# Patch-embedding convolutions, one attention block, and gated expert feed-forward layers

A Trainium2 kernel in raw Bass, and a series of changes to it. Each change is traced through the code, then its result is given.

The tensor engine runs the convolutional steps listed in `STEPS` into numbered PSUM units, and the scalar engine evicts them while the vector engine adds depthwise taps and fusions. Attention and the main feed-forward then run over eight groups `g`, software-pipelined: the tensor, scalar, vector and GpSimd engines each run a `body` for a group while earlier and later groups are in flight. A tail computes the class-token gate in bank 0, the last feed-forward group in banks 6 and 7, and five small experts in banks 0 to 5. Buffers such as `HIDT`, `HE`, `GT`, `EU` and `ER` are written by one or more engines and read by another or by the same one. Counting semaphores order the engines' accesses; each wait names the total that the increments must have reached.

## The inputs

The reference program's inputs, by name, type and shape:

~~~text
x: float32 [32, 3, 112, 112]
cls_tok: float32 [1, 1, 192]
L0_tok_pl_w: float32 [192, 3, 16, 16]
L0_tok_pl_b: float32 [192]
L0_tok_pl_dw: float32 [192, 1, 3, 3]
L0_tok_pl_pw: float32 [192, 192, 1, 1]
L0_tok_pl_pwb: float32 [192]
L0_tok_pg_w1: float32 [192, 768, 1, 1]
L0_tok_pg_b1: float32 [192]
L0_tok_pg_dw: float32 [192, 1, 3, 3]
L0_tok_pg_pw: float32 [192, 192, 1, 1]
L0_tok_pg_pwb: float32 [192]
L0_tok_pg_w2: float32 [192, 192, 1, 1]
L0_tok_pg_b2: float32 [192]
L0_tok_alpha: float32 [1, 192, 1, 1]
L0_tok_f1_dw: float32 [192, 1, 3, 3]
L0_tok_f1_pw: float32 [192, 192, 1, 1]
L0_tok_f1_pwb: float32 [192]
L0_tok_f2_dw: float32 [192, 1, 3, 3]
L0_tok_f2_pw: float32 [192, 192, 1, 1]
L0_tok_f2_pwb: float32 [192]
L0_tok_f3_dw: float32 [192, 1, 3, 3]
L0_tok_f3_pw: float32 [192, 192, 1, 1]
L0_tok_f3_pwb: float32 [192]
L0_tok_ln_g: float32 [192]
L0_tok_ln_b: float32 [192]
L0_tok_cls: float32 [1, 1, 192]
L0_attn_w_qkv: float32 [192, 576]
L0_attn_w_out: float32 [192, 192]
L0_ffn_moe0_W1: float32 [192, 768]
L0_ffn_moe0_b1: float32 [768]
L0_ffn_moe0_W2: float32 [768, 192]
L0_ffn_moe0_b2: float32 [192]
L0_ffn_A1_W: float32 [5, 192, 768]
L0_ffn_A1_b: float32 [5, 768]
L0_ffn_A2_W: float32 [5, 768, 192]
L0_ffn_A2_b: float32 [5, 192]
L0_ffn_G_W: float32 [6, 192, 2]
L0_ffn_mids: int32 [64]
~~~

## The kernel

This version passes the check below. Parts that the changes do not touch are left out, as marked.

~~~python
from contextlib import ExitStack
import numpy as np
import concourse.bass as bass
from concourse import mybir
from concourse.alu_op_type import AluOpType as ALU
F32 = mybir.dt.float32
ACT = mybir.ActivationFunctionType
AXX = mybir.AxisListType.X
B, CIN, IMG, PATCH, D = 32, 3, 112, 16, 192
G = IMG // PATCH
NTOK = G * G
S = NTOK + 2
PIX = PATCH * PATCH
KPIX = CIN * PIX
KC = KPIX // 128
DA, DB = 128, D - 128
NCH, CI = 4, 8
CT = NTOK * CI
NPAIR = NCH // 2
HD = D // 2
NH, DH = 12, 16
HP = NH // 2
NG, GI = 8, 4
NT = B // 2
ROWS = 64
NMAIN = S - 6
HID = 768
HC = HID // 128
NCLS, NEXP = 6, 5
SCALE = float(D) ** -0.5
EPS = 1e-5
VEC = {}
# ... lines 33 to 41 left out
NVEC = _at + HC + NEXP * HC
LAYERS = ("loc", "g", "w2", "f1", "f2", "f3")
LW = 2 * D + 128
def vit_tower(nc, x, plw, w1k, had, pww, vec, bcw, cst, wqk, wout, mw1, mw2, a1, a2, gw, out_main, out_cls, h2x):
    ctx = ExitStack()
    with ctx:
        def sb(name, cols, parts=128):
            return ctx.enter_context(nc.sbuf_tensor(name, [parts, cols], F32))
        def sem(name):
            return ctx.enter_context(nc.semaphore(name))
# ... lines 52 to 64 left out
        WQK = sb("WQK", 2 * 2 * D, HD)
        WOUT = sb("WOUT", 2 * D, HD)
        PW = sb("PW", len(LAYERS) * LW)
        V = sb("V", NVEC)
        BC = sb("BC", 7 * D)
        CST = sb("CST", 128 + HP + 1)
        GW = sb("GW", 2 * NCLS * 2, HD)
        X = xreg[:, :].rearrange("p (c k n) -> p c k n", c=NCH, k=KC)
        WE = wereg[:, 0:KC * 2 * D].rearrange("p (k n) -> p k n", k=KC)
        W1K = hadreg[:, 0:CIN * 2 * D].rearrange("p (h c o) -> p h c o", h=2, c=CIN)
        HAD = hadreg[:, CIN * 2 * D:CIN * 2 * D + 2 * PIX].rearrange("p (h x) -> p h x", h=2)
        GA = gelreg[:, :].rearrange("p (b c n) -> p b c n", b=2, c=NCH)
        DWA = dwreg[:, :].rearrange("p (b c n) -> p b c n", b=2, c=NCH)
        GM = mixreg[:, 0:NCH * CT].rearrange("p (c n) -> p c n", c=NCH)
        DWM = mixreg[:, NCH * CT:2 * NCH * CT].rearrange("p (c n) -> p c n", c=NCH)
        def six(reg, i=0):
            return reg[:, i * 6 * CT:(i + 1) * 6 * CT].rearrange("p (u n) -> p u n", u=6)
        LOC, LM = six(locreg, 0), six(locreg, 1)
# ... lines 83 to 85 left out
        DG = xreg[:, 0:3 * 9 * 128].rearrange("p (f t n) -> p f t n", f=3, t=9)
# ... lines 87 to 89 left out
        BD = wereg[0:HD, :].rearrange("p (k i h j) -> p k i h j", k=2, i=GI, h=HP)
        QT = hadreg[0:HD, 0:2 * GI * ROWS].rearrange("p (k i j) -> p k i j", k=2, i=GI)
        KT2 = hadreg[0:HD, 2 * GI * ROWS:6 * GI * ROWS].rearrange("p (m d j) -> p m d j", m=2 * GI, d=2)
        T3 = gelreg[:, 0:NT * D]
        H = dwreg[:, 0:NT * D]
        H2 = mixreg[:, 0:NT * D]
        H2B = H
        HE = [g2reg[:, i * HC * 2 * HD:(i + 1) * HC * 2 * HD].rearrange("p (c r n) -> p c r n", c=HC, r=2)
              for i in range(2)]
        low = locreg[:, 6 * CT:12 * CT]
        HIDT = low[:, 0:HC * GI * ROWS].rearrange("p (c i j) -> p c i j", c=HC, i=GI)
        KV = low[:, HC * GI * ROWS:HC * GI * ROWS + GI * 2 * HP * 17].rearrange("p (i h d) -> p i h d", i=GI, d=17)
        P = g2reg[:, 0:2 * NH * ROWS].rearrange("p (u h j) -> p u h j", u=2, h=NH)
        PT = g2reg[:, 2 * NH * ROWS:2 * NH * ROWS + HP * 128].rearrange("p (a i) -> p a i", a=HP)
        XT = sb("XT", 2 * GI * S, HD)
        X2T = sb("X2T", 2 * GI * ROWS, HD)
        TOK = sb("TOK", 2 * 2 * 3 * B, HD)
        OTOK = sb("OTOK", D)
        OT = sb("OT", 2 * 128, HD)
        HC2 = sb("HC2", 2 * D, 96)
        EU = sb("EU", 4 * D, 96)
        ER = sb("ER", 4 * D, 96)
        GT = sb("GT", 64, 96)
        ST = sb("ST", 3 * 2 * 6)
        MV = sb("MV", 3 * 2 * 2)
        VE = sb("VE", 3 * 2)
        RS = sb("RS", 4 * 2)
        MX = sb("MX", 2 * NH)
        RD = sb("RD", NH)
        TH = sb("TH", 10)
        NEG = sb("NEG", 1)
        NIL = sb("NIL", 2)
        TOKv = TOK[:, :].rearrange("p (k r a n) -> p k r a n", k=2, r=2, a=3)
        IDN = CST[:, 0:128]
        HMASK = CST[0:HD, 128:128 + HP]
        PMASK = CST[:, 128 + HP:128 + HP + 1]
        BF3, LNG, LNB, MB2, EB3, EB4, EBK = (BC[:, i * D:(i + 1) * D] for i in range(7))
        def v(name, i=0):
            return V[:, VEC[name][0] + i:VEC[name][0] + i + 1]
        PSUM = ctx.enter_context(nc.psum_tensor("PSUM", [128, 8, 512], F32))
# ... lines 130 to 167 left out
        STEPS = [("w", 0), ("e", 0), ("e", 1), ("e", 2), ("e", 3), ("loc", 0), ("g", 0), ("w2", 0),
                 ("loc", 1), ("g", 1), ("w2", 1), ("f1", 0), ("p1", 1), ("f1", 1), ("p2", 0), ("f2", 0),
                 ("p2", 1), ("f2", 1), ("p3", 0), ("f3", 0), ("p3", 1), ("f3", 1)]
        UNITS = {"w": 4, "e": 3, "loc": 3, "g": 3, "w2": 3, "f1": 3, "f2": 3, "f3": 4, "p1": 1, "p2": 1, "p3": 1}
# ... lines 172 to 175 left out
        NUNITS = _n
        LAST = first_unit[STEPS[-1]]
        LAST_BANKS = (6, 7, 6, 7)
        DW = [("dw", 0), ("dw", 1), ("dw", 2), ("dw", 3), ("f1", 0), ("f1", 1), ("f2", 0), ("f2", 1), ("f3", 0), ("f3", 1)]
        dw_at = {b: i for i, b in enumerate(DW)}
        def on_pe(b):
            return ("p" + b[0][1:], b[1]) in STEPS
        def batch_units(b):
            kind, i = b
            if kind == "dw":
                return [(GA[:, 0, i, :], DWA[:, 0, i, :], "dw_loc"), (GA[:, 1, i, :], DWA[:, 1, i, :], "dw_g"),
                        (GM[:, i, :], DWM[:, i, :], "dw_mixed")]
            units = (2 * i, 2 * i + 1) if on_pe(b) else (2 * i, 2 * i + 1, 4 + i)
            return [(CUR[:, u, :], TAP[:, u, :], kind + ("_P" if u >= 4 else "_A")) for u in units]
        def centres_done(b):
            return sum(len(batch_units(c)) for c in DW[:dw_at[b] + 1])
        def taps_done(b):
            return 8 * centres_done(b)
        SHIFTS = [(dy, dx) for dy in (-1, 0, 1) for dx in (-1, 0, 1) if (dy, dx) != (0, 0)]
# ... lines 195 to 200 left out
        def units_of_pair(i):
            return (2 * i, 2 * i + 1, 4 + i)
        def bank_of(n):
            return n % 8 if n < LAST else LAST_BANKS[n - LAST]
        def bank(n, cols, parts=slice(0, 128)):
            return PSUM[parts, bank_of(n), 0:cols]
        def times(g, k, c=0):
            return k * g + c
        def wait(eng, s, value):
            if not isinstance(value, int) or value > 0:
                eng.wait_ge(s, value)
        @block.sync
        def _(sp):
            sp.dma_start(HAD, had).then_inc(ld_had, 16)
            sp.dma_start(W1K, w1k).then_inc(ld_had, 16)
            sp.dma_start(WE[:, :, 0:DA], plw[:, :, 0:DA]).then_inc(ld_plw, 16)
            sp.dma_start(WE[:, :, 2 * DA:2 * DA + DB], plw[:, :, DA:D]).then_inc(ld_plw, 16)
            sp.dma_start(X[:, 0, :, :], x[:, 0, :, :]).then_inc(ld_x[0], 16)
            sp.dma_start(V[:, :], vec).then_inc(ld_vec, 16)
            for c in range(1, NCH):
                sp.dma_start(X[:, c, :, :], x[:, c, :, :]).then_inc(ld_x[c], 16)
            sp.dma_start(PW[:, :], pww).then_inc(ld_pw, 16)
            sp.dma_start(CST[:, :], cst).then_inc(ld_cst, 16)
            sp.dma_start(BC[:, :], bcw).then_inc(ld_bc, 16)
            sp.dma_start(WQK[:, :], wqk).then_inc(ld_attn, 16)
            sp.dma_start(WOUT[:, :], wout).then_inc(ld_attn, 16)
            sp.dma_start(MW1[:, :], mw1).then_inc(ld_moe, 16)
            sp.dma_start(MW2[:, :], mw2).then_inc(ld_moe, 16)
            sp.dma_start(A2[:, :], a2).then_inc(ld_a2, 16)
            sp.dma_start(GW[:, :], gw).then_inc(ld_gw, 16)
            sp.wait_ge(acc_done, first_unit[("p3", NPAIR - 1)] + 1)
            sp.dma_start(A1[:, :, :, :], a1).then_inc(ld_a1, 16)
            def store(g):
                wait(sp, y_ready, times(g, 1, 1))
                sp.dma_start(out_main[:, bass.ds(times(g, 2 * D), 2 * D)], Y).then_inc(y_free, 16)
            with sp.Fori(0, NG - 1) as g:
                store(g)
            sp.wait_ge(h2_ready, NT)
            for e in range(2):
                sp.dma_start(h2x[:, e, :, :], H2[ROWS * e + NMAIN:ROWS * e + S, :].rearrange("p (t c) -> p t c", c=D)).then_inc(h2x_stored, 16)
            sp.wait_ge(h2x_stored, 32)
            for a in range(3):
                for r in range(2):
                    row = (2 * a + r - 2) % NCLS
                    sp.dma_start(HC2[B * a:B * a + B, r * D:(r + 1) * D], h2x[row, :, :, :].rearrange("e t c -> (e t) c")).then_inc(hc_loaded, 16)
            store(NG - 1)
            sp.wait_ge(e_mix, 8)
            sp.dma_start(out_cls, ER[:, 2 * D:4 * D]).then_inc(cls_stored, 16)
            sp.wait_ge(cls_stored, 16)
            sp.wait_ge(y_free, 16 * (NG + 1))
        @block.tensor
        def _(pe):
            def mm(out, lhsT, rhs, start, stop):
                return nc.tensor.matmul(out, lhsT, rhs, start=start, stop=stop)
            def free_bank(n):
                if 8 <= n < LAST:
                    pe.wait_ge(acc_read, n - 7)
                elif n >= LAST + 2:
                    pe.wait_ge(acc_read, n - 1)
            def haar_weights():
                pe.wait_ge(ld_had, 32)
# ... lines 262 to 266 left out
            def embed(c):
# ... lines 268 to 271 left out
                for j, w0 in enumerate((0, DA, 2 * DA)):
                    if c == 0 and j == 1:
                        pe.wait_ge(acc_read, 4)
                    free_bank(n + j)
                    for k in range(KC):
                        last = mm(bank(n + j, CT), WE[:, k, w0:w0 + 128], X[:, c, k, :], k == 0, k == KC - 1)
                    last.then_inc(acc_done, 1)
            def pointwise(layer, i):
# ... lines 280 to 282 left out
                if layer in ("loc", "g"):
                    pe.wait_ge(tap, taps_done(("dw", 2 * i + 1)))
                    b = ("loc", "g").index(layer)
                    half = slice(DB * b, DB * b + DB)
                    a_in = [DWA[:, b, 2 * i + j, :] for j in range(2)]
                    b_in = [(half, DWM[half, 2 * i + j, :]) for j in range(2)]
                else:
                    if layer == "w2":
                        pe.wait_ge(acc_read, first_unit[("g", i)] + 3)
                        src = G2
                    else:
                        pe.wait_ge(tap, taps_done((layer, i)))
                        if on_pe((layer, i)):
                            pe.wait_ge(acc_read, first_unit[("p" + layer[1], i)] + 1)
                        src = TAP
                    a_in = [src[:, 2 * i + j, :] for j in range(2)]
                    b_in = [(slice(DB * j, DB * j + DB), src[DB * j:DB * j + DB, 4 + i, :]) for j in range(2)]
                for j in range(2):
                    free_bank(n + j)
                    half, rhs = b_in[j]
                    mm(bank(n + j, CT), wa[:, 0:DA], a_in[j], True, False)
                    mm(bank(n + j, CT), wb[half, 0:DA], rhs, False, True).then_inc(acc_done, 1)
                free_bank(n + 2)
                outs = [PSUM[DB * j:DB * j + DB, bank_of(n + 2), 0:CT] for j in range(2)]
# ... lines 307 to 317 left out
            def depthwise(layer, i):
# ... lines 319 to 321 left out
                if layer == 2:
                    pe.wait_ge(acc_read, first_unit[("f1", i)] + 3)
                else:
                    pe.wait_ge(fused, nfused[("w2" if layer == 1 else "f2", i)])
                src, acc = CUR[:, 4 + i, :], bank(n, CT)
                mm(acc, DG[:, layer - 1, 4, :], src, True, False)
# ... lines 328 to 331 left out
            def f3_tiles(i, q):
# ... lines 333 to 336 left out
                pe.wait_ge(d3_ready, 2 * i + q // 2 + 1)
                pe.wait_ge(acc_read, first_unit[("p3", i)] + 1)
                for u in range(2):
                    t = 8 * i + 2 * q + u
# ... lines 341 to 360 left out
            for st in STEPS[:-1]:
                step(*st)
            def halves(n, cols):
                return PSUM[0:HD, n, 0:2 * cols].rearrange("p (k n) -> p k n", k=2)
            def transpose_in(src, n):
# ... lines 366 to 376 left out
            def t2(g):
                wait(pe, xn2_ready, times(g, 2, 2))
                transpose_in(XN2, 0).then_inc(t2_done, 1)
# ... lines 380 to 441 left out
            def project(g, u):
# ... lines 443 to 447 left out
                last.then_inc(proj_done, 1)
            def ffn_up(g, j):
                if j == 0:
                    wait(pe, x2_ready, times(g, 1, 1))
                    wait(pe, gelu_done, times(g, 3))
                elif j == 1:
                    wait(pe, y_ready, times(g, 1))
                else:
                    wait(pe, gelu_done, times(g, 3, 1))
                x2 = X2T[:, :].rearrange("p (k i j) -> p k i j", k=2, i=GI)
                for c in (2 * j, 2 * j + 1):
                    for k in range(2):
                        last = mm(PSUM[:, 6 + j % 2, (c % 2) * GI * NMAIN:(c % 2 + 1) * GI * NMAIN],
                                  MW1[:, k * HID + c * 128:k * HID + (c + 1) * 128], x2[:, k, :, 0:NMAIN],
                                  k == 0, k == 1)
                last.then_inc(f1_done, 1)
            def ffn_down(g, u):
                if u == 0:
                    wait(pe, gelu_done, times(g, 3, 3))
                for c in range(HC):
                    last = mm(PSUM[:, 7, u * D:(u + 1) * D], HIDT[:, c, 2 * u:2 * u + 2, :],
                              MW2[:, c * D:(c + 1) * D], c == 0, c == HC - 1)
                if u == 1:
                    last.then_inc(f2_done, 1)
            def body(g, ahead, ffn, down):
                scores(g, 0)
                if ahead:
                    t1(g + 1)
                if down:
                    ffn_down(g - 2, 1)
                if ffn:
                    t2(g - 1)
                else:
                    f3_tiles(NPAIR - 1, 0)
                scores(g, 1)
                if ahead:
                    q_or_k(g + 1, 0)
                if ffn:
                    ffn_up(g - 1, 0)
                    ffn_up(g - 1, 1)
                else:
                    f3_tiles(NPAIR - 1, 1)
                transpose_probs(g, 0)
                if ahead:
                    q_or_k(g + 1, 1)
                attend(g, 0, ahead)
                transpose_probs(g, 1)
                if ffn:
                    ffn_up(g - 1, 2)
                else:
                    f3_tiles(NPAIR - 1, 2)
                transpose_out(g, 0, ahead)
                attend(g, 1, ahead)
                if ahead:
                    kt(g + 1)
                project(g, 0)
                transpose_out(g, 1, ahead)
                if ffn:
                    ffn_down(g - 1, 0)
                else:
                    f3_tiles(NPAIR - 1, 3)
                project(g, 1)
            pe.wait_ge(ld_cst, 16)
            pe.wait_ge(ld_attn, 32)
            pe.wait_ge(ld_moe, 32)
            pe.wait_ge(acc_read, LAST)
            t1(0)
            q_or_k(0, 0)
            q_or_k(0, 1)
            kt(0)
            pe.wait_ge(pads_zero, 2)
            body(0, True, False, False)
            pe.wait_ge(acc_read, NUNITS)
            body(1, True, True, False)
            with pe.Fori(2, NG - 1) as g:
                body(g, True, True, True)
            body(NG - 1, False, True, True)
            ffn_down(NG - 2, 1)
            t2(NG - 1)
            pe.wait_ge(tok_ready, NG)
            pe.wait_ge(ld_gw, 16)
            gwv = GW[:, :].rearrange("p (k r a n) -> p k r a n", k=2, r=2, a=3)
            for r in range(2):
                for a in range(3):
                    for k in range(2):
                        last = mm(PSUM[B * a:B * a + B, 0, 2 * r:2 * r + 2], TOKv[:, k, r, a, :], gwv[:, k, r, a, :],
                                  k == 0, k == 1)
            last.then_inc(gate_done, 1)
            for j in range(3):
                ffn_up(NG - 1, j)
            pe.wait_ge(ld_a1, 16)
            for n, (a, c0, c1) in enumerate(((0, 0, 6), (1, 0, 6), (2, 0, 6), (3, 0, 3), (3, 3, 6), (4, 0, 3), (4, 3, 6))):
                w = 64 if a < 3 else 96
                nb = 1 + n if n < 5 else n - 4
                if n >= 5:
                    pe.wait_ge(e1_read, n - 4)
                for c in range(c0, c1):
                    for k in range(2):
                        rhs = TOKv[:, k, :, a, :] if a < 3 else TOKv[:, k, a - 3, :, :]
                        last = mm(PSUM[:, nb, (c - c0) * w:(c - c0 + 1) * w],
                                  A1[:, k, a, c * 128:(c + 1) * 128], rhs, k == 0, k == 1)
                last.then_inc(e1_done, 1)
                if n == 2:
                    ffn_down(NG - 1, 0)
                    ffn_down(NG - 1, 1)
            pe.wait_ge(ld_a2, 16)
            pe.wait_ge(e1_read, 3)
            a2v = A2[:, :].rearrange("p (c e n) -> p c e n", c=HC, e=NEXP)
            pe.wait_ge(gate_max, 1)
            for r in range(2):
                for c in range(HC):
                    last = mm(PSUM[0:96, 0, r * D:(r + 1) * D], HE[0][:, c, r, :], a2v[:, c, 3 + r, :], c == 0, c == HC - 1)
            last.then_inc(e2_done, 1)
            pe.wait_ge(e1_read, 7)
            for r in range(2):
                for c in range(HC):
                    for a in range(3):
                        last = mm(PSUM[B * a:B * a + B, 3, r * D:(r + 1) * D], HE[1][:, c, r, B * a:B * a + B],
                                  a2v[:, c, a, :], c == 0, c == HC - 1)
            last.then_inc(e2_done, 1)
        @block.scalar
        def _(act):
            def read(n, done=1):
                act.wait_ge(acc_done, n + 1)
            def centre_taps(b):
                for src, dst, f in batch_units(b):
                    nc.scalar.activation(dst, src, ACT.Copy, scale=v(f, 4)).then_inc(centre, 1)
            def haar_evict():
                for j, (m, c0, nco) in enumerate(((0, 0, 2), (0, 2, 1), (1, 0, 2), (1, 2, 1))):
                    read(j)
                    src = bank(j, nco * D).rearrange("p (c o) -> p c o", o=D)
                    dst = WE[:, 2 * c0 + m:2 * (c0 + nco - 1) + m + 1:2, :]
                    nc.scalar.activation(dst[:, :, DA:2 * DA], src[:, :, 0:DA], ACT.Copy)
                    nc.scalar.activation(dst[:, :, 2 * DA + DB:], src[:, :, DA:D], ACT.Copy).then_inc(acc_read, 1)
            def embed_evict(c):
                n = first_unit[("e", c)]
                for j, (dst, bias) in enumerate(((GA[:, 0, c, :], "bias_loc"), (GA[:, 1, c, :], "bias_g"),
                                                 (GM[:, c, :], "bias_mixed"))):
                    read(n + j)
                    nc.scalar.activation(dst, bank(n + j, CT), ACT.Gelu, bias=v(bias)).then_inc(acc_read, 1)
                act.wait_ge(acc_read, n + 3)
                centre_taps(("dw", c))
            def pointwise_evict(layer, i):
                n = first_unit[(layer, i)]
                for j, u in enumerate(units_of_pair(i)):
                    part = "_P" if j == 2 else "_A"
                    p = (j == 2)
                    read(n + j)
                    src = bank(n + j, CT)
                    if layer == "loc":
                        nc.scalar.activation(LOC[:, u, :], src, ACT.Identity, bias=v("plb" + part))
                        if i == 0 and j == 0:
                            act.wait_ge(gate_step, 8)
                        nc.scalar.activation(LM[:, u, :], src, ACT.Identity, bias=TH[:, 8 + p:9 + p],
                                             scale=TH[:, 4 + p:5 + p]).then_inc(acc_read, 1)
                    elif layer == "g":
                        nc.scalar.activation(G2[:, u, :], src, ACT.Gelu, bias=v("pgb" + part)).then_inc(acc_read, 1)
                    elif layer == "w2":
                        nc.scalar.activation(CUR[:, u, :], src, ACT.Copy, scale=TH[:, 2 + p:3 + p]).then_inc(acc_read, 1)
                    else:
                        nc.scalar.activation(CUR[:, u, :], src, ACT.Relu, bias=v(layer + "b" + part)).then_inc(acc_read, 1)
            def by_image(src, dst):
                s = src.rearrange("p (t i) -> p i t", i=CI)
                d = dst.rearrange("p (i r) -> p i r", r=ROWS)
# ... lines 612 to 619 left out
            def depthwise_evict(layer, i):
                n = first_unit[("p%d" % layer, i)]
                read(n)
                if layer == 3:
                    act.wait_ge(d3_zero, 1)
                    by_image(bank(n, CT), D3P[:, i * CI * ROWS:(i + 1) * CI * ROWS]).then_inc(acc_read, 1)
                else:
                    nc.scalar.activation(TAP[:, 4 + i, :], bank(n, CT), ACT.Copy).then_inc(acc_read, 1)
            def f3_evict(i, q):
                n = first_unit[("f3", i)] + q
                read(n)
                nc.scalar.activation(T3[:, (4 * i + q) * 2 * D:(4 * i + q + 1) * 2 * D], bank(n, 2 * D),
                                     ACT.Copy).then_inc(acc_read, 1)
            act.wait_ge(ld_vec, 16)
            a0 = VEC["alpha_A"][0]
            nc.scalar.activation(TH[:, 0:2], V[:, a0:a0 + 2], ACT.Tanh).then_inc(tanh_done, 1)
            act.wait_ge(ld_plw, 32)
            haar_evict()
            for c in range(NCH):
                embed_evict(c)
            for i in range(NPAIR):
                pointwise_evict("loc", i)
                pointwise_evict("g", i)
                pointwise_evict("w2", i)
                act.wait_ge(fused, nfused[("w2", i)])
                centre_taps(("f1", i))
            for i in range(NPAIR):
                if on_pe(("f1", i)):
                    depthwise_evict(1, i)
                pointwise_evict("f1", i)
                act.wait_ge(acc_read, first_unit[("f1", i)] + 3)
                centre_taps(("f2", i))
            depthwise_evict(2, 0)
            pointwise_evict("f2", 0)
            depthwise_evict(2, 1)
            act.wait_ge(fused, nfused[("f2", 0)])
            centre_taps(("f3", 0))
            pointwise_evict("f2", 1)
            act.wait_ge(fused, nfused[("f2", 1)])
            centre_taps(("f3", 1))
            depthwise_evict(3, 0)
# ... lines 661 to 663 left out
            depthwise_evict(3, 1)
            def halves(n, cols):
                return PSUM[0:HD, n, 0:2 * cols].rearrange("p (k n) -> p k n", k=2)
            def xt(g):
# ... lines 668 to 671 left out
            def x2t(g):
                wait(act, t2_done, times(g, 1, 1))
                wait(act, tok_ready, times(g, 1))
                wait(act, f1_done, times(g, 3))
                nc.scalar.activation(X2T[:, :], PSUM[0:HD, 0, :], ACT.Copy).then_inc(x2_ready, 1)
# ... lines 677 to 687 left out
            def kv(g):
                for n in range(2):
                    wait(act, kt_done, times(g, 2, n + 1))
                    wait(act, av_done, times(g, 2))
                    for r in range(2):
                        half = slice(ROWS * r, ROWS * r + ROWS)
                        for i in range(2):
                            src = PSUM[half, 4 + n, i * D:(i + 1) * D].rearrange("p (a d) -> p a d", d=2 * DH)
                            dst = KV[half, 2 * n + i, r:NH:2, 0:DH]
                            last = nc.scalar.activation(dst, src[:, :, r * DH:(r + 1) * DH], ACT.Copy)
                    last.then_inc(kv_ready, 1)
            def exps(g, u):
                wait(act, d_ready, times(g, 2, u + 1))
                nc.scalar.activation(P[:, u, :, 0:S], P[:, u, :, 0:S], ACT.Exp, scale=SCALE).then_inc(p_ready, 1)
            def probs_lo(g, u):
                wait(act, pt_done, times(g, 2, u + 1))
                wait(act, av_done, times(g, 2, u))
                nc.scalar.activation(PT[:, 0:3, :].rearrange("p a i -> p (a i)"), PSUM[:, 4, 0:384], ACT.Copy).then_inc(pt_lo, 1)
            def ot(g, u):
                wait(act, ot_done, times(g, 2, u + 1))
                wait(act, proj_done, times(g, 2, u))
                nc.scalar.activation(OT[:, :], PSUM[0:HD, 1 - u, 0:256], ACT.Copy).then_inc(ot_ready, 1)
            def gelus(g, j):
                wait(act, f1_done, times(g, 3, j + 1))
                wait(act, f2_done, times(g, 1))
                for c in (2 * j, 2 * j + 1):
                    src = PSUM[:, 6 + j % 2, (c % 2) * GI * NMAIN:(c % 2 + 1) * GI * NMAIN].rearrange("p (i j) -> p i j", j=NMAIN)
                    last = nc.scalar.activation(HIDT[:, c, :, 0:NMAIN], src, ACT.Gelu, bias=v("moe_b1", c))
                last.then_inc(gelu_done, 1)
            def load_table(function):
                nc.scalar.activation(NIL[:, 1:2], NIL[:, 0:1], function)
            def body(g, ahead, ffn):
                if ahead:
                    xt(g + 1)
                exps(g, 0)
                if ffn:
                    x2t(g - 1)
                else:
                    f3_evict(NPAIR - 1, 0)
                if ahead:
                    qt(g + 1)
                exps(g, 1)
                load_table(ACT.Gelu)
                if not ffn:
                    f3_evict(NPAIR - 1, 1)
                probs_lo(g, 0)
                if ffn:
                    gelus(g - 1, 0)
                if ahead:
                    kt2(g + 1)
                if ffn:
                    gelus(g - 1, 1)
                probs_lo(g, 1)
                if ffn:
                    gelus(g - 1, 2)
                else:
                    f3_evict(NPAIR - 1, 2)
                ot(g, 0)
                load_table(ACT.Exp)
                if ahead:
                    kv(g + 1)
                ot(g, 1)
                if not ffn:
                    f3_evict(NPAIR - 1, 3)
            act.wait_ge(pads_zero, 2)
            xt(0)
            qt(0)
            kt2(0)
            d3(1)
            kv(0)
            body(0, True, False)
            body(1, True, True)
            with act.Fori(2, NG - 1) as g:
                body(g, True, True)
            body(NG - 1, False, True)
            x2t(NG - 1)
            act.wait_ge(gate_max, 2)
            nc.scalar.activation(GT[:, 4:8], GT[:, 4:8], ACT.Exp).then_inc(gate_exp, 1)
            for j in range(3):
                gelus(NG - 1, j)
            for n, (a, c0, c1) in enumerate(((0, 0, 6), (1, 0, 6), (2, 0, 6), (3, 0, 3), (3, 3, 6), (4, 0, 3), (4, 3, 6))):
                act.wait_ge(e1_done, n + 1)
                nb = 1 + n if n < 5 else n - 4
                w = 64 if a < 3 else 96
                for c in range(c0, c1):
                    src = PSUM[:, nb, (c - c0) * w:(c - c0 + 1) * w]
                    if a < 3:
                        src = src.rearrange("p (r n) -> p r n", r=2)
                        dst = HE[0][:, c, :, B * a:B * a + B]
                    else:
                        dst = HE[1][:, c, a - 3, :]
                    last = nc.scalar.activation(dst, src, ACT.Gelu, bias=v("exp_b1", a * HC + c))
                last.then_inc(e1_read, 1)
        @block.vector
        def _(dve):
            steps = [0]
            def step(ins):
                steps[0] += 1
                ins.then_inc(gate_step, 1)
                dve.wait_ge(gate_step, steps[0])
            dve.sem_inc(y_free, 16)
            dve.wait_ge(tanh_done, 1)
            dve.wait_ge(ld_vec, 16)
            p0, q0 = VEC["plb_A"][0], VEC["b2_A"][0]
            step(nc.vector.tensor_scalar(TH[:, 2:4], TH[:, 0:2], 1.0, 0.5, ALU.add, ALU.mult))
            step(nc.vector.tensor_scalar(TH[:, 4:6], TH[:, 2:4], -1.0, 1.0, ALU.mult, ALU.add))
            step(nc.vector.tensor_tensor(TH[:, 6:8], TH[:, 2:4], V[:, q0:q0 + 2], ALU.mult))
# ... lines 795 to 800 left out
            def taps(b, j0=0, j1=len(SHIFTS)):
# ... lines 802 to 805 left out
                for j in range(j0, j1):
                    dy, dx = SHIFTS[j]
                    for i, (src, dst, f) in enumerate(units):
                        if j:
                            dve.wait_ge(tap, before + len(units) * (j - 1) + i + 1)
                        acc = shifted(dst, dy, dx, False)
                        nc.vector.scalar_tensor_tensor(out=acc, in0=shifted(src, dy, dx, True),
                                                       scalar=v(f, (dy + 1) * 3 + dx + 1), in1=acc,
                                                       op0=ALU.mult, op1=ALU.add).then_inc(tap, 1)
            def fuse(layer, i, other):
                n = first_unit[(layer, i)]
                for j, u in enumerate(units_of_pair(i)):
                    dve.wait_ge(acc_read, n + j + 1)
                    nc.vector.tensor_tensor(CUR[:, u, :], CUR[:, u, :], other[:, u, :], ALU.add).then_inc(fused, 1)
            for c in range(NCH):
                taps(("dw", c))
# ... lines 822 to 828 left out
            fuse("f2", 1, LOC)
            def wait_bn(s, value):
                wait(dve, s, value)
                if not isinstance(value, int):
                    dve.sem_inc(passed, 1)
            def statistics(i, src, u):
                nc.vector.bn_stats(ST[:, (2 * i + u) * 6:(2 * i + u + 1) * 6], src).then_inc(stats[i], 1)
            def aggregate(i, u):
                return nc.vector.bn_aggr(MV[:, (2 * i + u) * 2:(2 * i + u + 1) * 2], ST[:, (2 * i + u) * 6:(2 * i + u + 1) * 6])
# ... lines 838 to 840 left out
            def mean(i, u):
                return MV[:, (2 * i + u) * 2:(2 * i + u) * 2 + 1]
# ... lines 843 to 845 left out
            def tokens_a(g):
                t3 = T3[:, bass.ds(times(g, 2 * D), 2 * D)].rearrange("p (u c) -> p u c", u=2)
                nc.vector.tensor_tensor(T3B2, t3, both(BF3), ALU.add).then_inc(biased, 1)
                wait_bn(biased, times(g, 1, 1))
                for u in range(2):
# ... lines 851 to 856 left out
            def tokens_b(g):
                wait(dve, rstd_masked, times(g, 1, 1))
                for u in range(2):
                    nc.vector.tensor_scalar(T3B[:, u * D:(u + 1) * D], T3B[:, u * D:(u + 1) * D], mean(0, u),
                                            RS[:, 6 + u:7 + u], ALU.subtract, ALU.mult).then_inc(norm3, 1)
                wait(dve, norm3, times(g, 2, 2))
                nc.vector.tensor_tensor(T3B2, T3B2, both(LNG), ALU.mult).then_inc(scaled, 1)
                wait(dve, scaled, times(g, 1, 1))
                h = H[:, bass.ds(times(g, 2 * D), 2 * D)]
                nc.vector.tensor_tensor(h.rearrange("p (u c) -> p u c", u=2), T3B2, both(LNB), ALU.add).then_inc(h_ready, 1)
            def tokens_c(g):
                wait_bn(h_ready, times(g, 1, 1))
# ... lines 869 to 875 left out
            def tokens_d(g):
                wait(dve, rstd[1], times(g, 1, 1))
                wait(dve, t1_done, times(g, 1))
                for u in range(2):
                    nc.vector.tensor_scalar(XN[:, u * D:(u + 1) * D], H[:, bass.ds(times(g, 2 * D, u * D), D)], mean(1, u),
                                            RS[:, 2 + u:3 + u], ALU.subtract, ALU.mult).then_inc(xn_ready, 1)
            def tokens(g):
                tokens_a(g)
# ... lines 884 to 910 left out
            def normalise(g, u):
# ... lines 912 to 916 left out
                r = RD[:, :].rearrange("p (h o) -> p h o", o=1).to_broadcast([128, NH, DH])
                nc.vector.tensor_tensor(OTOK[:, :].rearrange("p (h d) -> p h d", d=DH), av[:, :, 0:DH], r, ALU.mult).then_inc(o_ready, 1)
            def residual(g, u):
                wait(dve, proj_done, times(g, 2, u + 1))
                at = bass.ds(times(g, 2 * D, u * D), D)
                nc.vector.tensor_tensor(H2[:, at], PSUM[:, 1, 0:D], H[:, at], ALU.add).then_inc(h2_ready, 1)
                wait_bn(h2_ready, times(g, 2, u + 1))
                statistics(2, H2[:, at], u)
# ... lines 925 to 928 left out
            def norm2(g, u):
# ... lines 930 to 932 left out
                nc.vector.tensor_scalar(XN2[:, u * D:(u + 1) * D], H2[:, at], mean(2, u), RS[:, 4 + u:5 + u],
                                        ALU.subtract, ALU.mult).then_inc(xn2_ready, 1)
            def ffn_out(g):
                wait(dve, f2_done, times(g, 1, 1))
                wait(dve, h2b_ready, times(g, 1, 1))
                wait(dve, y_free, times(g, 16, 16))
                nc.vector.tensor_tensor(Y, PSUM[:, 7, 0:2 * D], H2B[:, bass.ds(times(g, 2 * D), 2 * D)], ALU.add).then_inc(y_ready, 1)
            def body(g, two_ahead, ahead, out):
                minus_max(g, 0)
                if two_ahead:
                    tokens_a(g + 2)
                minus_max(g, 1)
                if out:
                    ffn_out(g - 2)
                if two_ahead:
                    tokens_b(g + 2)
                probs_hi(g, 0)
                if two_ahead:
                    tokens_c(g + 2)
                normalise(g, 0)
                probs_hi(g, 1)
                if ahead:
                    block_diagonal(g + 1, 0)
                normalise(g, 1)
                if ahead:
                    block_diagonal(g + 1, 1)
                if two_ahead:
                    tokens_d(g + 2)
                residual(g, 0)
                residual(g, 1)
                norm2(g, 0)
                norm2(g, 1)
            dve.wait_ge(ld_bc, 16)
            dve.wait_ge(ld_cst, 16)
            taps(("f3", 1))
            dve.wait_ge(acc_read, first_unit[("f3", 0)] + 2)
            tokens_a(0)
            tokens_b(0)
# ... lines 971 to 980 left out
            body(1, True, True, False)
            dve.wait_ge(acc_read, NUNITS)
            with dve.Fori(2, NG - 2) as g:
                body(g, True, True, True)
            body(NG - 2, False, True, True)
            body(NG - 1, False, False, True)
            ffn_out(NG - 2)
            dve.wait_ge(gate_done, 1)
            lg = PSUM[0:96, 0, 0:4].rearrange("p (r n) -> p r n", r=2)
            def pairs(at):
                return GT[:, at:at + 4].rearrange("p (r n) -> p r n", r=2)
            def one(at):
                return GT[:, at:at + 2].rearrange("p (r o) -> p r o", o=1).to_broadcast([96, 2, 2])
            nc.vector.tensor_reduce(GT[:, 0:2], lg, AXX, ALU.max).then_inc(gate_dve, 1)
            dve.wait_ge(gate_dve, 1)
            nc.vector.tensor_tensor(pairs(4), lg, one(0), ALU.subtract).then_inc(gate_max, 2)
            dve.wait_ge(gate_exp, 1)
            chain = [1]
            def link(ins):
                chain[0] += 1
                ins.then_inc(gate_dve, 1)
                dve.wait_ge(gate_dve, chain[0])
            link(nc.vector.tensor_reduce(GT[:, 8:10], pairs(4), AXX, ALU.add))
            link(nc.vector.reciprocal(GT[:, 10:12], GT[:, 8:10]))
            link(nc.vector.tensor_tensor(pairs(12), pairs(4), one(10), ALU.mult))
            link(nc.vector.tensor_reduce(GT[:, 16:18], pairs(12), AXX, ALU.min))
            link(nc.vector.tensor_tensor(pairs(20), pairs(12), one(16), ALU.is_gt))
            link(nc.vector.tensor_tensor(pairs(24), pairs(20), pairs(12), ALU.mult))
            link(nc.vector.tensor_reduce(GT[:, 28:30], pairs(24), AXX, ALU.add))
            link(nc.vector.tensor_scalar(GT[:, 30:32], GT[:, 28:30], 1e-6, None, ALU.max))
            link(nc.vector.reciprocal(GT[:, 32:34], GT[:, 30:32]))
            link(nc.vector.tensor_tensor(pairs(36), pairs(24), one(32), ALU.mult))
            ffn_out(NG - 1)
            dve.wait_ge(e2_done, 2)
            dve.wait_ge(hc_loaded, 16 * NCLS)
            for r in range(2):
                cols = slice(r * D, (r + 1) * D)
                nc.vector.tensor_tensor(EU[:, cols], PSUM[0:96, 0, cols], (EB3, EB4)[r][0:96, :], ALU.add).then_inc(e_mix, 1)
                nc.vector.tensor_tensor(EU[:, 2 * D + r * D:2 * D + (r + 1) * D], PSUM[0:96, 3, cols], EBK[0:96, :], ALU.add).then_inc(e_mix, 1)
            for r in range(2):
                cols = slice(r * D, (r + 1) * D)
                dve.wait_ge(e_mix, 4)
                nc.vector.scalar_tensor_tensor(out=ER[:, cols], in0=EU[:, cols], scalar=GT[:, 36 + 2 * r:37 + 2 * r],
                                               in1=HC2[:, cols], op0=ALU.mult, op1=ALU.add).then_inc(e_mix, 1)
            for r in range(2):
                cols = slice(r * D, (r + 1) * D)
                dve.wait_ge(e_mix, 5 + r)
                nc.vector.scalar_tensor_tensor(out=ER[:, 2 * D + r * D:2 * D + (r + 1) * D], in0=EU[:, 2 * D + r * D:2 * D + (r + 1) * D],
                                               scalar=GT[:, 37 + 2 * r:38 + 2 * r], in1=ER[:, cols],
                                               op0=ALU.mult, op1=ALU.add).then_inc(e_mix, 1)
        @block.gpsimd
        def _(gp):
            gp.wait_ge(acc_done, first_unit[("e", NCH - 1)] + 3)
            gp.wait_ge(ld_vec, 16)
            gp.wait_ge(ld_cst, 16)
            for k, f in enumerate(("f1_P", "f2_P", "f3_P")):
                w = V[:, VEC[f][0]:VEC[f][0] + 9].rearrange("p (t o) -> p t o", o=1).to_broadcast([128, 9, 128])
                gp.tensor_tensor(DG[:, k, :, :], IDN.rearrange("p (o n) -> p o n", o=1).to_broadcast([128, 9, 128]), w,
                                 ALU.mult).then_inc(dg_ready, 1)
            gp.wait_ge(acc_done, first_unit[("g", 1)] + 3)
            gp.memset(mixreg[:, 0:(B + B // 2) * ROWS], 0.0).then_inc(d3_zero, 1)
            gp.wait_ge(acc_done, first_unit[("w2", 1)] + 3)
            gp.wait_ge(fused, 6)
            gp.memset(QT[:, :, :, S:ROWS], 0.0)
            gp.memset(KT2[:, :, :, S:ROWS], 0.0)
# ... lines 1046 to 1055 left out
            def norms(g):
                wait(gp, var_eps[0], times(g, 1, 1))
                power(0, 0, 2).then_inc(rstd[0], 1)
                wait(gp, rstd[0], times(g, 1, 1))
                gp.tensor_tensor(RS[:, 6:8], RS[:, 0:2], PMASK.to_broadcast([128, 2]), ALU.mult).then_inc(rstd_masked, 1)
                wait(gp, var_eps[1], times(g, 1, 1))
                power(1, 2, 2).then_inc(rstd[1], 1)
            def norm2(g):
# ... lines 1064 to 1067 left out
                gp.tensor_tensor(H2B[:, at].rearrange("p (u c) -> p u c", u=2), H2[:, at].rearrange("p (u c) -> p u c", u=2),
                                 MB2.rearrange("p (o c) -> p o c", o=1).to_broadcast([128, 2, D]), ALU.add).then_inc(h2b_ready, 1)
            def class_tokens(g):
                wait(gp, x2_ready, times(g, 1, 1))
# ... lines 1072 to 1084 left out
            def body(g, ffn, two_ahead):
                if ffn:
                    class_tokens(g - 1)
                if two_ahead:
                    norms(g + 2)
                norm2(g)
# ... lines 1091 to 1107 left out
def kernel(**inputs):
# ... lines 1109 to 1115 left out
    def rows(m, k):
        return m.reshape(k, m.shape[0] // k, -1).transpose(1, 0, 2)
# ... lines 1118 to 1130 left out
    def part_a(w):
        return w.reshape(D, -1)[:DA]
    def part_p(w):
        return np.concatenate([w.reshape(D, -1)[DA:]] * 2)
    def mixed(p, q):
        return np.concatenate([p.reshape(D, -1)[DA:], q.reshape(D, -1)[DA:]])
# ... lines 1137 to 1145 left out
    def wide(row, n=128):
        return np.broadcast_to(row.reshape(1, D), (n, D))
# ... lines 1148 to 1174 left out
    args = [nc.dram_tensor(k, w.shape, mybir.dt.from_np(w.dtype), kind="ExternalInput").ap() for k, w in arrays.items()]
    args.append(nc.dram_tensor("out_main", (128, NT * D), F32, kind="ExternalOutput").ap())
    args.append(nc.dram_tensor("out_cls", (96, 2 * D), F32, kind="ExternalOutput").ap())
    args.append(nc.dram_tensor("h2x", (NCLS, 2, NT, D), F32, kind="Internal").ap())
# ... lines 1179 to 1184 left out
~~~

## The check

Each version is built for the chip and then run in the instruction-level simulator with its race detector on. The run must end, and the outputs must be finite and agree with the reference within bounds. A version can fail by a data race (a PSUM bank conflict among them), a semaphore race, a deadlock, NaN or inf, wrong values, a read of memory that it has not written, or a refusal by the build. The simulator fills memory that was never written with NaN and refuses most reads of bytes that still belong to an earlier tile.

## Change 1, to the kernel above

~~~diff
--- before.py
+++ after.py
@@ -524,6 +524,9 @@
             body(NG - 1, False, True, True)
             ffn_down(NG - 2, 1)
             t2(NG - 1)
+            ffn_up(NG - 1, 0)
+            ffn_up(NG - 1, 1)
+            ffn_up(NG - 1, 2)
             pe.wait_ge(tok_ready, NG)
             pe.wait_ge(ld_gw, 16)
             gwv = GW[:, :].rearrange("p (k r a n) -> p k r a n", k=2, r=2, a=3)
@@ -533,8 +536,6 @@
                         last = mm(PSUM[B * a:B * a + B, 0, 2 * r:2 * r + 2], TOKv[:, k, r, a, :], gwv[:, k, r, a, :],
                                   k == 0, k == 1)
             last.then_inc(gate_done, 1)
-            for j in range(3):
-                ffn_up(NG - 1, j)
             pe.wait_ge(ld_a1, 16)
             for n, (a, c0, c1) in enumerate(((0, 0, 6), (1, 0, 6), (2, 0, 6), (3, 0, 3), (3, 3, 6), (4, 0, 3), (4, 3, 6))):
                 w = 64 if a < 3 else 96
@@ -562,9 +563,9 @@
             for r in range(2):
                 for c in range(HC):
                     for a in range(3):
-                        last = mm(PSUM[B * a:B * a + B, 3, r * D:(r + 1) * D], HE[1][:, c, r, B * a:B * a + B],
+                        last = mm(PSUM[B * a:B * a + B, 3 + r, 0:D], HE[1][:, c, r, B * a:B * a + B],
                                   a2v[:, c, a, :], c == 0, c == HC - 1)
-            last.then_inc(e2_done, 1)
+                last.then_inc(e2_done, 1)
         @block.scalar
         def _(act):
             def read(n, done=1):
@@ -761,8 +762,6 @@
                 body(g, True, True)
             body(NG - 1, False, True)
             x2t(NG - 1)
-            act.wait_ge(gate_max, 2)
-            nc.scalar.activation(GT[:, 4:8], GT[:, 4:8], ACT.Exp).then_inc(gate_exp, 1)
             for j in range(3):
                 gelus(NG - 1, j)
             for n, (a, c0, c1) in enumerate(((0, 0, 6), (1, 0, 6), (2, 0, 6), (3, 0, 3), (3, 3, 6), (4, 0, 3), (4, 3, 6))):
@@ -778,6 +777,8 @@
                         dst = HE[1][:, c, a - 3, :]
                     last = nc.scalar.activation(dst, src, ACT.Gelu, bias=v("exp_b1", a * HC + c))
                 last.then_inc(e1_read, 1)
+            act.wait_ge(gate_max, 2)
+            nc.scalar.activation(GT[:, 4:8], GT[:, 4:8], ACT.Exp).then_inc(gate_exp, 1)
         @block.vector
         def _(dve):
             steps = [0]
@@ -994,6 +995,7 @@
             nc.vector.tensor_reduce(GT[:, 0:2], lg, AXX, ALU.max).then_inc(gate_dve, 1)
             dve.wait_ge(gate_dve, 1)
             nc.vector.tensor_tensor(pairs(4), lg, one(0), ALU.subtract).then_inc(gate_max, 2)
+            ffn_out(NG - 1)
             dve.wait_ge(gate_exp, 1)
             chain = [1]
             def link(ins):
@@ -1010,24 +1012,24 @@
             link(nc.vector.tensor_scalar(GT[:, 30:32], GT[:, 28:30], 1e-6, None, ALU.max))
             link(nc.vector.reciprocal(GT[:, 32:34], GT[:, 30:32]))
             link(nc.vector.tensor_tensor(pairs(36), pairs(24), one(32), ALU.mult))
-            ffn_out(NG - 1)
-            dve.wait_ge(e2_done, 2)
+            dve.wait_ge(e2_done, 1)
+            for r in range(2):
+                cols = slice(r * D, (r + 1) * D)
+                nc.vector.tensor_tensor(EU[:, cols], PSUM[0:96, 0, cols], (EB3, EB4)[r][0:96, :], ALU.add).then_inc(e_mix, 1)
             dve.wait_ge(hc_loaded, 16 * NCLS)
             for r in range(2):
                 cols = slice(r * D, (r + 1) * D)
-                nc.vector.tensor_tensor(EU[:, cols], PSUM[0:96, 0, cols], (EB3, EB4)[r][0:96, :], ALU.add).then_inc(e_mix, 1)
-                nc.vector.tensor_tensor(EU[:, 2 * D + r * D:2 * D + (r + 1) * D], PSUM[0:96, 3, cols], EBK[0:96, :], ALU.add).then_inc(e_mix, 1)
-            for r in range(2):
-                cols = slice(r * D, (r + 1) * D)
-                dve.wait_ge(e_mix, 4)
+                dve.wait_ge(e_mix, 1 + r)
                 nc.vector.scalar_tensor_tensor(out=ER[:, cols], in0=EU[:, cols], scalar=GT[:, 36 + 2 * r:37 + 2 * r],
                                                in1=HC2[:, cols], op0=ALU.mult, op1=ALU.add).then_inc(e_mix, 1)
             for r in range(2):
                 cols = slice(r * D, (r + 1) * D)
-                dve.wait_ge(e_mix, 5 + r)
-                nc.vector.scalar_tensor_tensor(out=ER[:, 2 * D + r * D:2 * D + (r + 1) * D], in0=EU[:, 2 * D + r * D:2 * D + (r + 1) * D],
-                                               scalar=GT[:, 37 + 2 * r:38 + 2 * r], in1=ER[:, cols],
-                                               op0=ALU.mult, op1=ALU.add).then_inc(e_mix, 1)
+                second = slice((2 + r) * D, (3 + r) * D)
+                dve.wait_ge(e2_done, 2 + r)
+                nc.vector.tensor_tensor(EU[:, second], PSUM[0:96, 3 + r, 0:D], EBK[0:96, :], ALU.add).then_inc(e_mix, 1)
+                dve.wait_ge(e_mix, 5 + 2 * r)
+                nc.vector.scalar_tensor_tensor(out=ER[:, second], in0=EU[:, second], scalar=GT[:, 37 + 2 * r:38 + 2 * r],
+                                               in1=ER[:, cols], op0=ALU.mult, op1=ALU.add).then_inc(e_mix, 1)
         @block.gpsimd
         def _(gp):
             gp.wait_ge(acc_done, first_unit[("e", NCH - 1)] + 3)
~~~

The change issues the last `ffn_up` calls before the gate matmuls, moves the gate `Exp` after the expert evictions, moves `ffn_out(NG - 1)` ahead of the gate chain, and splits the last expert output over banks 3 and 4. Two things are to be checked: whether every new `e2_done` and `e_mix` threshold covers the data read after it, and whether the reordered engine streams wait on each other without a cycle.

`e2_done` rises three times: after bank 0, after bank 3 (`r = 0`) and after bank 4 (`r = 1`). The vector engine waits for 1 before reading bank 0 and for `2 + r` before bank `3 + r`. `pe.wait_ge(e1_read, 7)` puts the matmuls into banks 3 and 4 after all seven evictions. `e_mix` counts two `EU` writes (1, 2), two `ER` writes (3, 4), then `EU` and `ER` alternating (5 to 8). The waits `1 + r` and `5 + 2 * r` equal the counts of the `EU` writes read next, and 8 is the last `ER` write. Every threshold covers its data.

The moved `ffn_up` calls need `x2_ready` 8, `gelu_done` 21, `y_ready` 7 and `gelu_done` 22. `gelus(NG - 1, 0)` now follows `x2t(NG - 1)` directly, and `ffn_out(NG - 2)` precedes `dve.wait_ge(gate_done, 1)`, so the gate matmuls are reached. The subtraction raises `gate_max` to 2 before `ffn_out(NG - 1)` waits for `f2_done` 8, which needs `gelu_done` 24. The `Exp` needs only `e1_done` 7 and `gate_max` 2. No cycle forms.

Verdict: it passes the check.

Result: the version passed the check.

## Change 2, on top of change 1

~~~diff
--- before.py
+++ after.py
@@ -537,6 +537,16 @@
                                   k == 0, k == 1)
             last.then_inc(gate_done, 1)
             pe.wait_ge(ld_a1, 16)
+            a2v = A2[:, :].rearrange("p (c e n) -> p c e n", c=HC, e=NEXP)
+            def second_layer(r):
+                if r == 0:
+                    pe.wait_ge(ld_a2, 16)
+                    pe.wait_ge(e1_read, 3)
+                    pe.wait_ge(gate_max, 1)
+                for c in range(HC):
+                    last = mm(PSUM[0:96, 0, r * D:(r + 1) * D], HE[0][:, c, r, :], a2v[:, c, 3 + r, :], c == 0, c == HC - 1)
+                if r == 1:
+                    last.then_inc(e2_done, 1)
             for n, (a, c0, c1) in enumerate(((0, 0, 6), (1, 0, 6), (2, 0, 6), (3, 0, 3), (3, 3, 6), (4, 0, 3), (4, 3, 6))):
                 w = 64 if a < 3 else 96
                 nb = 1 + n if n < 5 else n - 4
@@ -548,17 +558,10 @@
                         last = mm(PSUM[:, nb, (c - c0) * w:(c - c0 + 1) * w],
                                   A1[:, k, a, c * 128:(c + 1) * 128], rhs, k == 0, k == 1)
                 last.then_inc(e1_done, 1)
-                if n == 2:
-                    ffn_down(NG - 1, 0)
-                    ffn_down(NG - 1, 1)
-            pe.wait_ge(ld_a2, 16)
-            pe.wait_ge(e1_read, 3)
-            a2v = A2[:, :].rearrange("p (c e n) -> p c e n", c=HC, e=NEXP)
-            pe.wait_ge(gate_max, 1)
-            for r in range(2):
-                for c in range(HC):
-                    last = mm(PSUM[0:96, 0, r * D:(r + 1) * D], HE[0][:, c, r, :], a2v[:, c, 3 + r, :], c == 0, c == HC - 1)
-            last.then_inc(e2_done, 1)
+                if n < 2:
+                    ffn_down(NG - 1, n)
+                elif n in (4, 6):
+                    second_layer(n // 2 - 2)
             pe.wait_ge(e1_read, 7)
             for r in range(2):
                 for c in range(HC):
@@ -744,8 +747,8 @@
                 else:
                     f3_evict(NPAIR - 1, 2)
                 ot(g, 0)
-                load_table(ACT.Exp)
                 if ahead:
+                    load_table(ACT.Exp)
                     kv(g + 1)
                 ot(g, 1)
                 if not ffn:
@@ -777,8 +780,10 @@
                         dst = HE[1][:, c, a - 3, :]
                     last = nc.scalar.activation(dst, src, ACT.Gelu, bias=v("exp_b1", a * HC + c))
                 last.then_inc(e1_read, 1)
-            act.wait_ge(gate_max, 2)
-            nc.scalar.activation(GT[:, 4:8], GT[:, 4:8], ACT.Exp).then_inc(gate_exp, 1)
+                if n == 0:
+                    act.wait_ge(gate_max, 2)
+                    nc.scalar.activation(GT[:, 4:8], GT[:, 4:8], ACT.Exp).then_inc(gate_exp, 1)
+                    load_table(ACT.Gelu)
         @block.vector
         def _(dve):
             steps = [0]
@@ -995,7 +1000,6 @@
             nc.vector.tensor_reduce(GT[:, 0:2], lg, AXX, ALU.max).then_inc(gate_dve, 1)
             dve.wait_ge(gate_dve, 1)
             nc.vector.tensor_tensor(pairs(4), lg, one(0), ALU.subtract).then_inc(gate_max, 2)
-            ffn_out(NG - 1)
             dve.wait_ge(gate_exp, 1)
             chain = [1]
             def link(ins):
@@ -1012,6 +1016,7 @@
             link(nc.vector.tensor_scalar(GT[:, 30:32], GT[:, 28:30], 1e-6, None, ALU.max))
             link(nc.vector.reciprocal(GT[:, 32:34], GT[:, 30:32]))
             link(nc.vector.tensor_tensor(pairs(36), pairs(24), one(32), ALU.mult))
+            ffn_out(NG - 1)
             dve.wait_ge(e2_done, 1)
             for r in range(2):
                 cols = slice(r * D, (r + 1) * D)
~~~

The change interleaves `ffn_down` and a new `second_layer` with the expert matmuls, moves the gate `Exp` after the first expert eviction, puts `ffn_out(NG - 1)` after the gate chain, and skips one table load. Two things are to be checked: whether `second_layer` finds `HE[0]` complete and bank 0 already read, and whether the `gate_max` wait inside the eviction loop can be met without a cycle.

`HE[0]` is written by the evictions of `n` 0, 1 and 2, which take `e1_read` to 3. The vector engine's last read of the logits in bank 0 is the subtraction, whose completion adds 2 to `gate_max`. `second_layer(0)` waits for `e1_read` 3 and `gate_max` 1, and `second_layer(1)` follows it on the same engine. The single `e2_done` increment for bank 0 is on the last matmul of `r == 1`; the Trainium skill's TensorE page says matmuls complete in program order, so 1 covers both column ranges.

The `gate_max` wait follows the eviction of `n == 0`, past `e1_done` 1. The gate matmuls precede that group on the tensor engine, so `gate_done` is already 1. `ffn_out(NG - 2)` is done too, since `ffn_up(NG - 1, 1)` needed `y_ready` 7, so the vector engine goes straight to the subtraction. `ffn_down(NG - 1, 0)` needs `gelu_done` 24, and all `gelus` precede the wait. `ffn_out(NG - 1)` needs only `f2_done` 8 from the tensor engine, and no later matmul writes its bank 7. No cycle forms.

Verdict: it passes the check.

Result: the version passed the check.

## Change 3, on top of change 2

~~~diff
--- before.py
+++ after.py
@@ -765,6 +765,8 @@
                 body(g, True, True)
             body(NG - 1, False, True)
             x2t(NG - 1)
+            act.wait_ge(gate_max, 2)
+            nc.scalar.activation(GT[:, 4:8], GT[:, 4:8], ACT.Exp).then_inc(gate_exp, 1)
             for j in range(3):
                 gelus(NG - 1, j)
             for n, (a, c0, c1) in enumerate(((0, 0, 6), (1, 0, 6), (2, 0, 6), (3, 0, 3), (3, 3, 6), (4, 0, 3), (4, 3, 6))):
~~~

The change adds a wait on `gate_max` and an `Exp` over `GT[:, 4:8]` after `x2t(NG - 1)`, keeping the `Exp` inside the expert eviction loop. Two things are to be checked: whether every activation writing `GT[:, 4:8]` is ordered against the vector reads and leaves the value they need, and whether the gate matmuls can be reached while `gelus(NG - 1, 0)` is still held behind `gate_max`.

Two activations now write `GT[:, 4:8]` in place: the added `Exp` after `x2t(NG - 1)` and the one under `if n == 0`. Of the gate semaphores both wait only for `gate_max` 2, which the single subtraction supplies. The first would raise `gate_exp` to 1 and let the vector engine read `pairs(4)` for the sum and the product. The second has no wait on `gate_dve`, so it would be unordered against those reads and would exponentiate the columns again. That is a fault, but it lies behind the first `Exp`.

The subtraction stands behind `dve.wait_ge(gate_done, 1)`, and the gate matmuls that raise `gate_done` follow `ffn_up(NG - 1, 2)`. That call waits for `gelu_done` 22. Seven earlier groups give 21, and the next increment is on `gelus(NG - 1, 0)`, behind the added wait.

So the scalar engine holds at `gate_max` 0 of 2, the vector engine at `gate_done` 0 of 1, and the tensor engine at `gelu_done` 21 of 22, each waiting for the next in a circle. The gate matmuls are never issued, and the loop's `Exp` is never reached.

Verdict: it deadlocks.

Result: the version deadlocked.

~~~text
DeadlockException: Deadlock detected!
simulate(): machine quiescent with 23 timeline(s) still parked — deadlock:
  Core 0: ACT waits for DVE, DVE waits for PE, PE waits for ACT.
  The program has branches, so an instruction said to be still to come may never run.
  Core 0: ACT is stuck at I-1546 (Activation, kernel.py:769): gate_max (Sem183) is 0 and must be >= 2. DVE I-2599 (TensorTensor, kernel.py:1004) would add 2, but comes 2 instructions after I-2597, where DVE is stuck.
  Core 0: DVE is stuck at I-2597 (TensorReduce, kernel.py:1002): gate_done (Sem182) is 0 and must be >= 1. PE I-999 (Matmult, kernel.py:254) would add 1, but comes 16 instructions after I-982, where PE is stuck.
[cut]
~~~

## Change 4, to the kernel above

~~~diff
--- before.py
+++ after.py
@@ -569,8 +569,11 @@
         def _(act):
             def read(n, done=1):
                 act.wait_ge(acc_done, n + 1)
-            def centre_taps(b):
-                for src, dst, f in batch_units(b):
+            def centre_taps(b, ready=None, value=0):
+                units = batch_units(b)
+                for j, (src, dst, f) in enumerate(units):
+                    if ready is not None:
+                        act.wait_ge(ready, value + j + 1)
                     nc.scalar.activation(dst, src, ACT.Copy, scale=v(f, 4)).then_inc(centre, 1)
             def haar_evict():
                 for j, (m, c0, nco) in enumerate(((0, 0, 2), (0, 2, 1), (1, 0, 2), (1, 2, 1))):
@@ -585,8 +588,7 @@
                                                  (GM[:, c, :], "bias_mixed"))):
                     read(n + j)
                     nc.scalar.activation(dst, bank(n + j, CT), ACT.Gelu, bias=v(bias)).then_inc(acc_read, 1)
-                act.wait_ge(acc_read, n + 3)
-                centre_taps(("dw", c))
+                centre_taps(("dw", c), acc_read, n)
             def pointwise_evict(layer, i):
                 n = first_unit[(layer, i)]
                 for j, u in enumerate(units_of_pair(i)):
@@ -638,11 +640,10 @@
             for c in range(NCH):
                 embed_evict(c)
             for i in range(NPAIR):
+                pointwise_evict("g", i)
                 pointwise_evict("loc", i)
-                pointwise_evict("g", i)
                 pointwise_evict("w2", i)
-                act.wait_ge(fused, nfused[("w2", i)])
-                centre_taps(("f1", i))
+                centre_taps(("f1", i), fused, nfused[("w2", i)] - 3)
             for i in range(NPAIR):
                 if on_pe(("f1", i)):
                     depthwise_evict(1, i)
~~~

The change gives `centre_taps` one wait per unit on `acc_read` or `fused`, and makes the scalar engine evict "g" before "loc" in each pair. Two things are to be checked: whether every waiter on `acc_read` still gets the eviction its count stands for under the new order, and whether each per-unit threshold in `centre_taps` covers the write of the source unit it reads.

Counting `UNITS` through `STEPS`, pair 0 has "loc" at units 16 to 18, "g" at 19 to 21 and "w2" at 22 to 24; pair 1 has 25 to 27, 28 to 30 and 31 to 33. Evicting "g" first makes `acc_read` 17 to 19 stand for units 19 to 21. `free_bank(n)` takes `n - 7` to mean that unit `n - 8` is read, which could mislead units 24 to 26 and 33 to 35. But "w2" first waits for `first_unit[("g", i)] + 3`, which is 22 or 31, when all six units are evicted in either order. `fuse` on "w2" waits for larger counts. The tensor engine needs no "loc" eviction to finish "g" of the same pair, so the order cannot stall.

For "dw", `embed_evict` writes the three sources in the order of `batch_units`, taking `acc_read` to `n + j + 1`, the value each tap waits for. For "f1", `fuse` adds units in the order `(2 * i, 2 * i + 1, 4 + i)`, one `fused` increment each, so `nfused[("w2", i)] - 3 + j + 1` covers unit `j`. Each source is complete.

Verdict: it passes the check.

Result: the version passed the check.
